# A change to a kernel

A Trainium2 kernel in raw Bass. Each change is traced through the code before it is run; then its result is given, and at the end why.

## The inputs

From the reference program:

~~~python
kernel_name = 'mk_cond_seq_d2_seqx_r8_71e28d'
~~~

The reference program's inputs, by name, type and shape:

~~~text
x: float32 [4, 256, 256]
cond_2048: float32 [4, 256]
mask_1x1xSxS_ff0: float32 [1, 1, 256, 256]
L0_cond_W_ada: float32 [512, 256]
L0_cond_b_ada: float32 [512]
L0_cond_Wq: float32 [256, 256]
L0_cond_Wkd: float32 [64, 256]
L0_cond_Wku: float32 [64, 64]
L0_cond_Wvu: float32 [64, 64]
L0_cond_Wo: float32 [256, 256]
L1_cond_Wqkv: float32 [768, 256]
L1_cond_q_bias: float32 [256]
L1_cond_v_bias: float32 [256]
L1_cond_scale_mul_log: float32 [1, 16, 1, 1]
L1_cond_Wproj: float32 [256, 256]
L1_cond_bproj: float32 [256]
L1_cond_Wada: float32 [1536, 256]
L1_cond_bada: float32 [1536]
L1_cond_Wfc1: float32 [1024, 256]
L1_cond_bfc1: float32 [1024]
L1_cond_Wfc2: float32 [256, 1024]
L1_cond_bfc2: float32 [256]
~~~

## The kernel

This version passes the check below. Parts that the changes do not touch are left out, as marked.

~~~python
import concourse.bass as bass
from concourse import mybir
from contextlib import ExitStack
B, T, C = 4, 256, 256
P = 128
NT, NC = T // P, C // P
H, D, HKV = 16, 16, 4
GROUP = 4
NG = H // GROUP
HID = 4 * C
NF = HID // P
SLOT = 64
STACK = 3 * D
KVW = HKV * D
QK0 = C + KVW
W0 = C + 2 * KVW
NEG = -1e30
LOWEST = -3e38
LN0_EPS, LN1_EPS = 1e-5, 1e-6
ADA0, ADA1 = 4, 8
NADA = ADA0 + ADA1
SB = 0
TB, NTB = 2, 3
OB = 5
MB = 6
XB = 7
S_USES = (3, 4)
S_ALL = (S_USES[0] * NG, S_USES[1] * NG)
FILL_ORDER = ((4, 0, 1, 2, 3), (0, 4, 1, 5, 2, 6, 3, 7))
FILL_BANK = ((7, 0, 1, 2, 3), (7, 0, 1, 2, 3, 4, 0, 1))
FILL_DVE = ((2, 4), (2, 4, 6))
FILLS = (5, 8)
N_DVE = (len(FILL_DVE[0]), len(FILL_DVE[1]))
N_ACT = (FILLS[0] - N_DVE[0], FILLS[1] - N_DVE[1])
QKV_USES = (2, 3)
GB = (2, 3, 4, 6)
SEQ_A, SEQ_P = (8, 9), (13, 25, 3)
def build(nc, x, condT, w_adaT, w_ada1T, b_adaT, b_gamma, wqT, wkd, wkuvT, woT, wqkvT, q_bias, v_bias,
          scale_log, wprojT, bproj, wfc1T, bfc1T, wfc2T, bfc2, bias_q, bias_k, ident_d, rope_d, hide_q_d,
          hide_k_d, sel_d, out):
    f32, f32r, bf16 = mybir.dt.float32, mybir.dt.float32r, mybir.dt.bfloat16
    ALU, ACT, AX = mybir.AluOpType, mybir.ActivationFunctionType, mybir.AxisListType
    ctx = ExitStack()
    with ctx:
        def sb(name, shape, dt=f32):
            return ctx.enter_context(nc.sbuf_tensor(name, shape, dt))
        def sem(name):
            return ctx.enter_context(nc.semaphore(name))
# ... lines 49 to 56 left out
        wo_sb = sb("wo_sb", [P, NC, C])
        wqkv_sb = sb("wqkv_sb", [P, NC, 3 * C])
        wproj_sb = sb("wproj_sb", [P, NC, C])
# ... lines 60 to 65 left out
        ident = sb("ident", [P, P])
        ident_b = sb("ident_b", [P, P], bf16)
        ident_r = sb("ident_r", [P, P], f32r)
        rope = sb("rope", [P, NT, 2, D])
        hide_f = sb("hide_f", [P, 2, 384])
        hide_q = sb("hide_q", [P, 384], bf16)
        hide_k = sb("hide_k", [P, 384], bf16)
        sel_f = sb("sel_f", [2 * GROUP, GROUP, P])
        sel = sb("sel", [2 * GROUP, GROUP, P], f32r)
        bias_f = sb("bias_f", [P, 2, NT, T])
        bias_hi = sb("bias_hi", [P, 2, NT, T], f32r)
        bias_lo = sb("bias_lo", [P, 2, NT, T], f32r)
# ... lines 78 to 107 left out
        qkT = [qkT1[:, 0:(H + HKV) // 2, :], qkT1[:]]
# ... lines 109 to 111 left out
        m_parts = sb("m_parts", [P, NG, NT, GROUP, 2])
        mT = sb("mT", [2 * GROUP, 2, 3 * P], f32r)
        prob = sb("prob", [P, 2, GROUP, 2 * T])
        oT_raw = sb("oT_raw", [P, T])
        den = sb("den", [P, NT, GROUP])
        o = sb("o", [P, NT, C])
        oT = sb("oT", [P, NC, T])
        scaled = sb("scaled", [P, NT, C])
        gT = prob[:].rearrange("p a h q -> p (a h q)")[:, 0:NF * T].rearrange("p (f q) -> p f q", f=NF)
        ps = ctx.enter_context(nc.psum_tensor("ps", [P, 8, 512], f32))
# ... lines 122 to 125 left out
        x_first, x_rest = sem("x_first"), sem("x_rest")
        def per_layer(name, n=2):
            return [sem(f"{name}{L}") for L in range(n)]
        pre_seq, xn_ready, xnT_done = per_layer("pre_seq", 3), per_layer("xn_ready", 3), per_layer("xnT_done", 3)
        var_ready, rstd_ready, hT_ready = per_layer("var_ready", 3), per_layer("rstd_ready", 3), per_layer("hT_ready", 3)
        qkv_done, raw_ready, v_ready = per_layer("qkv_done"), per_layer("raw_ready"), per_layer("v_ready")
        biased_ready, stack_ready = sem("biased_ready"), per_layer("stack_ready")
        fill_done, fill_act, fill_dve = per_layer("fill_done"), per_layer("fill_act"), per_layer("fill_dve")
        att_seq = per_layer("att_seq")
        s_done, max_done, m_ready = per_layer("s_done"), per_layer("max_done"), per_layer("m_ready")
        mT_done, mT_ready = per_layer("mT_done"), per_layer("mT_ready")
        st_done, exp_done, av_done = per_layer("st_done"), per_layer("exp_done"), per_layer("av_done")
        oT_evac, otr_done, o_ready = per_layer("oT_evac"), per_layer("otr_done"), per_layer("o_ready")
        oc_done, oc_ready = per_layer("oc_done"), per_layer("oc_ready")
        proj_done, x_ready = per_layer("proj_done"), per_layer("x_ready")
# ... lines 141 to 143 left out
        COND_IN, CONSTS_IN, LATE_IN = 5 * 16, 11 * 16, 11 * 16
# ... lines 145 to 152 left out
        def _(sp):
            sp.dma_start(condT_sb[:], condT.rearrange("(k p) b -> p k b", p=P)).then_inc(cond_in, 16)
            sp.dma_start(xs[:, 0], x_v[0]).then_inc(x_first, 16)
            sp.dma_start(ident[:], ident_d).then_inc(consts_in, 16)
            sp.dma_start(w_ada_sb[:], wide(w_adaT)).then_inc(cond_in, 16)
            sp.dma_start(w_ada1_sb[:], wide(w_ada1T)).then_inc(cond_in, 16)
# ... lines 159 to 221 left out
        def _(act):
            act.dma_start(scale_sb[:], rows(scale_log)).then_inc(late_in, 16)
            act.dma_start(wqkv_sb[:, 0, :], wqkvT[0:P, :]).then_inc(late_in, 16)
            act.dma_start(wqkv_sb[:, 1, :], wqkvT[P:C, :]).then_inc(late_in, 16)
            act.dma_start(qv_bias_sb[:, 0], rows(q_bias)).then_inc(late_in, 16)
            act.dma_start(qv_bias_sb[:, 1], rows(v_bias)).then_inc(late_in, 16)
            act.dma_start(out_bias_sb[:, 0], rows(bproj)).then_inc(late_in, 16)
            act.dma_start(out_bias_sb[:, 1], rows(bfc2)).then_inc(late_in, 16)
            act.dma_start(wproj_sb[:], wide(wprojT)).then_inc(late_in, 16)
            act.dma_start(bfc1_sb[:], bfc1T).then_inc(late_in, 16)
            act.dma_start(wfc1_sb[:], wide(wfc1T)).then_inc(late_in, 16)
            act.dma_start(wfc2_sb[:], wide(wfc2T)).then_inc(late_in, 16)
            act.wait_ge(cond_in, COND_IN)
            nc.scalar.activation(silu_e[:], condT_sb[:], ACT.Exp, scale=-1.0).then_inc(silu_exp, 1)
            act.wait_ge(sm_min, 1)
            nc.scalar.activation(sm[:], sm_l[:], ACT.Exp).then_inc(sm_ready, 1)
            def modulate(u, L):
                act.wait_ge(xnT_done[L], u + 1)
                at_scale = (0, ADA0, ADA0 + 2)[L]
                at_shift = (2, ADA0 + 4, ADA0 + 6)[L]
                for c in range(NC):
                    nc.scalar.activation(hT[:, c, :], ps[:, XB, c * T:(c + 1) * T], ACT.Identity,
                                         bias=ada_now[:, at_shift + c:at_shift + c + 1],
                                         scale=ada_now[:, at_scale + c:at_scale + c + 1]).then_inc(hT_ready[L], 1)
            def take_qkv(u, L, n):
                act.wait_ge(qkv_done[L], u * QKV_USES[L] + n + 1)
                if L == 0:
                    nc.scalar.activation(vraw[:, n, 0:KVW], ps[:, XB, QK0:W0], ACT.Copy)
                    ins = nc.scalar.activation(qk[:, n, 0:QK0], ps[:, XB, 0:QK0], ACT.Copy)
                elif n < NT:
                    ins = nc.scalar.activation(qk[:, n, :], ps[:, XB, :], ACT.Copy)
                else:
                    ins = nc.scalar.activation(vraw[:].rearrange("p t c -> p (t c)"), ps[:, XB, :], ACT.Copy)
                ins.then_inc(raw_ready[L], 1)
            def take_fills(u, L):
                for n in range(FILLS[L]):
                    if n not in FILL_DVE[L]:
                        blk = 2 * FILL_ORDER[L][n]
                        act.wait_ge(fill_done[L], u * FILLS[L] + n + 1)
                        nc.scalar.activation(qkT[L][:, blk:blk + 2, :].rearrange("p j t -> p (j t)"),
                                             ps[:, FILL_BANK[L][n], :], ACT.Copy).then_inc(fill_act[L], 1)
            def prepare(u, L):
                modulate(u, L)
                for n in range(QKV_USES[L]):
                    take_qkv(u, L, n)
                take_fills(u, L)
            def attention(i, L, u, LN):
                cols = 3 * P if L == 0 else 2 * T
                width = 3 * P if L == 0 else T
                for g in range(NG):
                    act.wait_ge(mT_done[L], i * NG + g + 1)
                    nc.scalar.activation(mT[:, g % 2, 0:width], ps[0:2 * GROUP, MB, 0:width],
                                         ACT.Copy).then_inc(mT_ready[L], 1)
                    if g >= 1 and LN < 2 and g <= QKV_USES[LN]:
                        take_qkv(u, LN, g - 1)
                    for j in range(GROUP):
                        n = GROUP * g + j
                        if j == 0 and g >= 2:
                            act.wait_ge(av_done[L], i * NG + g - 1)
                        act.wait_ge(st_done[L], i * H + n + 1)
                        nc.scalar.activation(prob[:, g % 2, j, 0:cols], ps[:, TB + n % NTB, 0:cols], ACT.Exp,
                                             scale=D ** -0.5 if L == 0 else 1.0).then_inc(exp_done[L], 1)
                    if g == 0:
                        modulate(u, LN)
                    else:
                        take_outputs(i, L, g - 1)
                if LN < 2:
                    take_fills(u, LN)
                take_outputs(i, L, NG - 1)
                act.wait_ge(oc_done[L], i + 1)
                nc.scalar.activation(oT[:].rearrange("p c t -> p (c t)"), ps[:, MB, :],
                                     ACT.Copy).then_inc(oc_ready[L], 1)
            def take_outputs(i, L, g):
                act.wait_ge(av_done[L], i * NG + g + 1)
                nc.scalar.activation(oT_raw[:], ps[:, OB, 0:T], ACT.Copy).then_inc(oT_evac[L], 1)
            def mlp(i, last):
                for f in range(NF):
                    act.wait_ge(fc1_done, i * NF + f + 1)
                    nc.scalar.activation(gT[:, f, :], ps[:, GB[f % len(GB)], 0:T], ACT.Gelu_apprx_tanh,
                                         bias=bfc1_sb[:, f:f + 1]).then_inc(gelu_done, 1)
                if not last:
                    modulate(i + 1, 2)
            prepare(0, 0)
            with act.Fori(0, B - 1) as i:
                attention(i, 0, i + 1, 0)
            attention(B - 1, 0, 0, 1)
            with act.Fori(0, B - 1) as i:
                attention(i, 1, i + 1, 1)
            attention(B - 1, 1, 0, 2)
            with act.Fori(0, B - 1) as i:
                mlp(i, False)
            mlp(B - 1, True)
        @block.vector
        def _(dve):
            def chain(sem, u, per):
                n = [0]
                def step(ins):
                    n[0] += 1
                    ins.then_inc(sem, 1)
                    dve.wait_ge(sem, u * per + n[0])
                def finish():
                    assert n[0] == per, (sem, n[0], per)
                return step, finish
            setup = [0]
            def done(ins):
                setup[0] += 1
                ins.then_inc(dve_setup, 1)
                dve.wait_ge(dve_setup, setup[0])
            dve.wait_ge(silu_exp, 1)
            done(nc.vector.tensor_scalar(silu_d[:], silu_e[:], 1.0, None, ALU.add))
            done(nc.vector.reciprocal(silu_r[:], silu_d[:]))
            done(nc.vector.tensor_tensor(siluT[:], condT_sb[:], silu_r[:], ALU.mult))
            nc.vector.tensor_copy(silu_b[:], siluT[:].unsqueeze(3).to_broadcast([P, NC, B, P])).then_inc(silu_ready, 1)
            dve.wait_ge(consts_in, CONSTS_IN)
            nc.vector.tensor_copy(ident_b[:], ident[:]).then_inc(setup_dve, 1)
            nc.vector.tensor_copy(ident_r[:], ident[:]).then_inc(setup_dve, 1)
            nc.vector.tensor_copy(hide_q[:], hide_f[:, 0, :]).then_inc(setup_dve, 1)
            nc.vector.tensor_copy(hide_k[:], hide_f[:, 1, :]).then_inc(setup_dve, 1)
            nc.vector.tensor_copy(sel[:], sel_f[:]).then_inc(setup_dve, 1)
            done(nc.vector.tensor_scalar(bias_f[:], bias_f[:], LOWEST, None, ALU.max))
            done(nc.vector.tensor_copy(bias_hi[:], bias_f[:]))
            nc.vector.tensor_tensor(bias_lo[:], bias_f[:], bias_hi[:].bitcast(f32), ALU.subtract).then_inc(setup_dve, 1)
            dve.wait_ge(late_in, LATE_IN)
            nc.vector.tensor_scalar(sm_l[:], scale_sb[:], 4.605170185988092, None, ALU.min).then_inc(sm_min, 1)
# ... lines 346 to 375 left out
            def norm_apply(u, L):
                dve.wait_ge(rstd_ready[L], u + 1)
                for t in range(NT):
                    nc.vector.tensor_scalar(xn[:, t, :], xs[:, u, t, :], mv[:, t, 0:1], rstd[:, t:t + 1],
                                            ALU.subtract, ALU.mult).then_inc(xn_ready[L], 1)
# ... lines 381 to 387 left out
            def rope_stack(u, t, step):
                nh = H + HKV
                dve.wait_ge(raw_ready[0], u * QKV_USES[0] + t + 1)
                xv = qk[:, t, 0:QK0].rearrange("p (h d) -> p h d", d=D)
                av = qk_a[:, t, 0:QK0].rearrange("p (h d) -> p h d", d=D)
                bv = qk_b[:, t, 0:QK0].rearrange("p (h d) -> p h d", d=D)
                cos = rope[:, t, 0, :].unsqueeze(1).to_broadcast([P, nh, D])
                nc.vector.tensor_tensor(av, xv, cos, ALU.mult)
                for lo, hi in ((0, D // 2), (D // 2, 0)):
                    sin = rope[:, t, 1, lo:lo + D // 2].unsqueeze(1).to_broadcast([P, nh, D // 2])
                    last = nc.vector.tensor_tensor(bv[:, :, lo:lo + D // 2], xv[:, :, hi:hi + D // 2], sin, ALU.mult)
                step(last)
                step(nc.vector.tensor_tensor(av, av, bv, ALU.add))
                for a in range(2):
                    src_q = qk_a[:, t, 0:C].rearrange("p (g a r d) -> p g a r d", a=2, r=4, d=D)[:, :, a]
                    dst_q = stack[0][:, t, 0:H, :].rearrange("p (g r a) s -> p g r a s", a=2, r=4)[:, :, :, a, :]
                    put_stack(step, src_q, lambda at: dst_q[:, :, :, at * D:(at + 1) * D], 2, 1)
                src_k = qk_a[:, t, C:QK0].rearrange("p (h d) -> p h d", d=D)
                put_stack(step, src_k, slots(0, t, H, HKV), 1, 2).then_inc(stack_ready[0], 1)
            def head_squares(u, t, step):
                dve.wait_ge(biased_ready, u * NT + t + 1)
                step(nc.vector.tensor_tensor(qk_a[:, t, :], qk[:, t, :], qk[:, t, :], ALU.mult))
                step(nc.vector.tensor_reduce(ss[:, t, :], qk_a[:, t, :].rearrange("p (h d) -> p h d", d=D),
                                             AX.X, ALU.add))
# ... lines 412 to 422 left out
            def norm_stack(t, step):
                step(nc.vector.tensor_tensor(
                    qk_b[:, t, :].rearrange("p (h d) -> p h d", d=D), qk[:, t, :].rearrange("p (h d) -> p h d", d=D),
                    rs[:, t, :].unsqueeze(2).to_broadcast([P, 2 * H, D]), ALU.mult))
                src_q = qk_b[:, t, 0:C].rearrange("p (h d) -> p h d", d=D)
                src_k = qk_b[:, t, C:2 * C].rearrange("p (h d) -> p h d", d=D)
                put_stack(step, src_q, slots(1, t, 0, H), 2, 1)
                put_stack(step, src_k, slots(1, t, H, H), 1, 2).then_inc(stack_ready[1], 1)
            def take_fills(u, L):
                for n in FILL_DVE[L]:
                    blk = 2 * FILL_ORDER[L][n]
                    dve.wait_ge(fill_done[L], u * FILLS[L] + n + 1)
                    nc.vector.tensor_copy(qkT[L][:, blk:blk + 2, :],
                                          ps[:, FILL_BANK[L][n], :].rearrange("p (j t) -> p j t", j=2))\
                        .then_inc(fill_dve[L], 1)
            def maxima(i, L, g, step):
                for n in range(S_USES[L]):
                    s = S_USES[L] * g + n
                    dve.wait_ge(s_done[L], i * S_ALL[L] + s + 1)
                    heads, t, nh = score_use(L, g, n)
                    nc.vector.tensor_reduce(negmax[:, heads:heads + nh, t],
                                            ps[:, SB + s % 2, :].rearrange("p (h k) -> p h k", h=nh),
                                            AX.X, ALU.max, negate=True).then_inc(max_done[L], 1)
                dve.wait_ge(max_done[L], i * S_ALL[L] + S_USES[L] * (g + 1))
                nm = negmax[:, GROUP * g:GROUP * (g + 1), :].rearrange("p h t -> p t h")
                step(nc.vector.tensor_copy(m_parts[:, g, :, :, 0].bitcast(f32r), nm))
                nc.vector.tensor_tensor(m_parts[:, g, :, :, 1], nm, m_parts[:, g, :, :, 0],
                                        ALU.subtract).then_inc(m_ready[L], 1)
            def divide(i, L, g, step):
                dve.wait_ge(otr_done[L], i * NG + g + 1)
                ov = ps[:, MB, 0:2 * P].rearrange("p (t h s) -> p t h s", t=NT, h=GROUP)
                step(nc.vector.reciprocal(den[:], ov[:, :, :, D]))
                for t in range(NT):
                    og = o[:, t, g * GROUP * D:(g + 1) * GROUP * D]
                    ogv, ovv = og.rearrange("p (h d) -> p h d", d=D), ov[:, t, :, 0:D]
                    dv = den[:, t, :].unsqueeze(2).to_broadcast([P, GROUP, D])
                    if L == 1:
                        ogv = og.rearrange("p (b a d) -> p a b d", a=2, d=D)
                        ovv = ovv.rearrange("p (a b) d -> p a b d", a=2)
                        dv = den[:, t, :].rearrange("p (a b) -> p a b", a=2).unsqueeze(3).to_broadcast([P, 2, 2, D])
                    last = nc.vector.tensor_tensor(ogv, ovv, dv, ALU.mult)
                last.then_inc(o_ready[L], 1)
            def residual(i, L, step):
                if L == 1:
                    dve.wait_ge(xb_ready[1], i + 1)
                dve.wait_ge(proj_done[L], i + 1)
                new = ps[:, OB, :].rearrange("p (t c) -> p t c", t=NT)
                if L == 1:
                    step(nc.vector.tensor_tensor(
                        scaled[:], new, gamma[:, i, 0, :].unsqueeze(1).to_broadcast([P, NT, C]), ALU.mult))
                    new = scaled[:]
                for t in range(NT):
                    nc.vector.tensor_tensor(xs[:, i, t, :], xs[:, i, t, :], new[:, t, :],
                                            ALU.add).then_inc(x_ready[L], 1)
            def prepare(u, L):
                step, finish = chain(pre_seq[L], u, SEQ_P[L])
                norm_stats(u, L, step)
                norm_apply(u, L)
                for t in range(NT):
                    rope_stack(u, t, step)
                take_fills(u, L)
                finish()
            def attention(i, L, u, LN):
                step, finish = chain(att_seq[L], i, SEQ_A[L])
                pre, pre_finish = chain(pre_seq[LN], u, SEQ_P[LN])
                maxima(i, L, 0, step)
                norm_stats(u, LN, pre)
                maxima(i, L, 1, step)
                norm_apply(u, LN)
                maxima(i, L, 2, step)
                if LN == 0:
                    rope_stack(u, 0, pre)
                if LN == 1:
                    head_squares(u, 0, pre)
                maxima(i, L, 3, step)
                divide(i, L, 0, step)
                if LN == 0:
                    rope_stack(u, 1, pre)
                divide(i, L, 1, step)
                if LN == 1:
                    head_squares(u, 1, pre)
                    head_norms(pre)
                    norm_stack(0, pre)
                    norm_stack(1, pre)
                divide(i, L, 2, step)
                if LN < 2:
                    take_fills(u, LN)
                divide(i, L, 3, step)
                residual(i, L, step)
                finish()
                pre_finish()
            def mlp(i, last):
                if not last:
                    pre, pre_finish = chain(pre_seq[2], i + 1, SEQ_P[2])
                    norm_stats(i + 1, 2, pre)
                    norm_apply(i + 1, 2)
                    pre_finish()
                dve.wait_ge(xb_ready[2], i + 1)
                for t in range(NT):
                    dve.wait_ge(fc2_done, i * NT + t + 1)
                    nc.vector.tensor_tensor(scaled[:, t, :], ps[:, SB + t, 0:C], gamma[:, i, 1, :], ALU.mult)\
                        .then_inc(scaled_ready[2], 1)
                    dve.wait_ge(scaled_ready[2], i * NT + t + 1)
                    nc.vector.tensor_tensor(xs[:, i, t, :], scaled[:, t, :], xs[:, i, t, :],
                                            ALU.add).then_inc(y_ready, 1)
            dve.wait_ge(x_first, 16)
            prepare(0, 0)
            dve.wait_ge(x_rest, 16)
            with dve.Fori(0, B - 1) as i:
                attention(i, 0, i + 1, 0)
            attention(B - 1, 0, 0, 1)
            with dve.Fori(0, B - 1) as i:
                attention(i, 1, i + 1, 1)
            attention(B - 1, 1, 0, 2)
            with dve.Fori(0, B - 1) as i:
                mlp(i, False)
            mlp(B - 1, True)
        @block.tensor
        def _(pe):
# ... lines 542 to 566 left out
            def transposed_norm(u, L):
                for t in range(NT):
                    pe.wait_ge(xn_ready[L], u * NT + t + 1)
                    for c in range(NC):
                        last = tr(ps[:, XB, c * T + t * P:c * T + (t + 1) * P], xn[:, t, c * P:(c + 1) * P], ident[:])
                last.then_inc(xnT_done[L], 1)
            def project_qkv(u, L, n):
                if n == 0:
                    pe.wait_ge(hT_ready[L], u * NC + NC)
                else:
                    pe.wait_ge(raw_ready[L], u * QKV_USES[L] + n)
                w = w0_sb if L == 0 else wqkv_sb
                if L == 0:
                    parts = ((n, 0, 0, W0),)
                elif n < NT:
                    parts = ((n, 0, 0, 2 * C),)
                else:
                    parts = tuple((t, t * C, 2 * C, 3 * C) for t in range(NT))
                for t, col, n0, n1 in parts:
                    for c in range(NC):
                        last = mm(ps[:, XB, col:col + n1 - n0], hT[:, c, t * P:(t + 1) * P], w[:, c, n0:n1],
                                  start=c == 0, stop=c == NC - 1)
                last.then_inc(qkv_done[L], 1)
            def transposed_stacks(u, L, n, before):
                if n == 0:
                    pe.wait_ge(stack_ready[L], u * NT + NT)
                    pe.wait_ge(raw_ready[L], (u + 1) * QKV_USES[L])
                    if before is not None:
                        pe.wait_ge(max_done[before[0]], (before[1] + 1) * S_ALL[before[0]])
                if n == 3 and before is not None:
                    pe.wait_ge(exp_done[before[0]], (before[1] + 1) * H)
                if n in (6, 7):
                    if n == 6:
                        pe.wait_ge(fill_act[L], u * N_ACT[L] + 2)
                    else:
                        pe.wait_ge(fill_dve[L], u * N_DVE[L] + 1)
                for j in range(2):
                    blk = 2 * FILL_ORDER[L][n] + j
                    for t in range(NT):
                        last = tr(ps[:, FILL_BANK[L][n], j * T + t * P:j * T + (t + 1) * P],
                                  stack[L][:, t, 2 * blk:2 * blk + 2, :].rearrange("p h s -> p (h s)"), ident[:])
                last.then_inc(fill_done[L], 1)
            def place(L, h):
                h = head_at(L, h)
                if L == 0:
                    return (h // 8) * 4 + h % 4, H // 2 + h // 8, SLOT * ((h // 4) % 2)
                return h // 2, H // 2 + h // 2, SLOT * (h % 2)
            def scores(i, L, g):
                for n in range(S_USES[L]):
                    s = S_USES[L] * g + n
                    if s >= 2:
                        pe.wait_ge(max_done[L], i * S_ALL[L] + s - 1)
                    bank = ps[:, SB + s % 2, :]
                    heads, t, nh = score_use(L, g, n)
                    keys = P if L == 0 and t == 0 else T
                    if L == 0:
                        hide = hide_q[:, 0:P] if t == 0 else hide_q[:, P:3 * P]
                        mm(bank, ident_b[:], hide.unsqueeze(1).to_broadcast([P, nh, keys]), start=True, stop=False)
                    else:
                        for j, part in enumerate((bias_hi, bias_lo)):
                            mm(bank, ident_r[:], part[:, 0, t, :].unsqueeze(1).to_broadcast([P, nh, keys]),
                               start=j == 0, stop=False)
                    for j in range(nh):
                        qb, kb, half = place(L, heads + j)
                        last = mm(bank[:, j * keys:(j + 1) * keys],
                                  qkT[L][half:half + STACK, qb, t * P:(t + 1) * P],
                                  qkT[L][half:half + STACK, kb, 0:keys], start=False, stop=j == nh - 1)
                    last.then_inc(s_done[L], 1)
            def transposed_maxima(i, L, g):
                pe.wait_ge(m_ready[L], i * NG + g + 1)
                if g >= 3:
                    pe.wait_ge(o_ready[L], i * NG + g - 2)
                for at, t in enumerate((0, 1, 1) if L == 0 else (0, 1)):
                    last = tr(ps[0:2 * GROUP, MB, at * P:(at + 1) * P],
                              m_parts[:, g, t].rearrange("p h a -> p (h a)"), ident[:])
                last.then_inc(mT_done[L], 1)
            def scores_T(i, L, g):
                pe.wait_ge(mT_ready[L], i * NG + g + 1)
                for j in range(GROUP):
                    n = GROUP * g + j
                    if n >= NTB:
                        pe.wait_ge(exp_done[L], i * H + n - NTB + 1)
                    qb, kb, half = place(L, n)
                    bank = ps[:, TB + n % NTB, :]
                    if L == 0:
                        mm(bank[:, 0:3 * P], ident_b[:], hide_k[:], start=True, stop=False)
                        mm(bank[:, 0:3 * P], sel[:, j, :], mT[:, g % 2, :], start=False, stop=False)
                        spans = ((0, 0, 0, T), (1, T, P, T))
                    else:
                        for a, part in enumerate((bias_hi, bias_lo)):
                            mm(bank, ident_r[:], part[:, 1].rearrange("p t q -> p (t q)"), start=a == 0, stop=False)
                        mm(bank, sel[:, j, :], mT[:, g % 2, 0:T].unsqueeze(1).to_broadcast([2 * GROUP, 2, T]),
                           start=False, stop=False)
                        spans = ((0, 0, 0, T), (1, T, 0, T))
                    for kt, col, q0, q1 in spans:
                        last = mm(bank[:, col:col + q1 - q0], qkT[L][half:half + STACK, kb, kt * P:(kt + 1) * P],
                                  qkT[L][half:half + STACK, qb, q0:q1], start=False, stop=kt == 1)
                    last.then_inc(st_done[L], 1)
            def outputs(i, L, g):
                if g == 0:
                    pe.wait_ge(v_ready[L], i + 1)
                else:
                    pe.wait_ge(oT_evac[L], i * NG + g)
                pe.wait_ge(exp_done[L], i * H + GROUP * (g + 1))
                for kt in range(2):
                    q0 = P if L == 0 and kt == 1 else 0
                    for j in range(GROUP):
                        vh = g if L == 0 else head_at(L, GROUP * g + j)
                        last = mm(ps[2 * D * j:2 * D * (j + 1), OB, q0:T], vaug[L][:, kt, vh, :],
                                  prob[:, g % 2, j, kt * T:kt * T + T - q0], start=kt == 0, stop=kt == 1)
                last.then_inc(av_done[L], 1)
            def transposed_outputs(i, L, g):
                pe.wait_ge(oT_evac[L], i * NG + g + 1)
                pe.wait_ge(mT_ready[L], i * NG + min(g + 3, NG))
                if g >= 1:
                    pe.wait_ge(o_ready[L], i * NG + g)
                for t in range(NT):
                    last = tr(ps[:, MB, t * P:(t + 1) * P], oT_raw[:, t * P:(t + 1) * P], ident[:])
                last.then_inc(otr_done[L], 1)
            def prepare(u, L):
                transposed_norm(u, L)
                for n in range(QKV_USES[L]):
                    project_qkv(u, L, n)
                for n in range(FILLS[L]):
                    transposed_stacks(u, L, n, None)
            def attention(i, L, u, LN):
                pe.wait_ge(fill_act[L], (i + 1) * N_ACT[L])
                pe.wait_ge(fill_dve[L], (i + 1) * N_DVE[L])
                scores(i, L, 0)
                for g in range(NG):
                    if g + 1 < NG:
                        scores(i, L, g + 1)
                    transposed_maxima(i, L, g)
                    if g >= 2:
                        transposed_outputs(i, L, g - 2)
                    if g >= 1 and LN < 2 and g <= QKV_USES[LN]:
                        project_qkv(u, LN, g - 1)
                    scores_T(i, L, g)
                    if g == 0:
                        transposed_norm(u, LN)
                    else:
                        outputs(i, L, g - 1)
                fills = FILLS[LN] if LN < 2 else 0
                transposed_outputs(i, L, NG - 2)
                for n in range(0, min(fills, 3)):
                    transposed_stacks(u, LN, n, (L, i))
                outputs(i, L, NG - 1)
                for n in range(3, fills):
                    transposed_stacks(u, LN, n, (L, i))
                transposed_outputs(i, L, NG - 1)
                pe.wait_ge(o_ready[L], i * NG + NG)
                for c in range(NC):
                    for t in range(NT):
                        last = tr(ps[:, MB, c * T + t * P:c * T + (t + 1) * P], o[:, t, c * P:(c + 1) * P], ident[:])
                last.then_inc(oc_done[L], 1)
                pe.wait_ge(oc_ready[L], i + 1)
                w = wo_sb if L == 0 else wproj_sb
                for t in range(NT):
                    for c in range(NC):
                        last = mm(ps[:, OB, t * C:(t + 1) * C], oT[:, c, t * P:(t + 1) * P], w[:, c, :],
                                  start=c == 0, stop=c == NC - 1)
                last.then_inc(proj_done[L], 1)
            def mlp(i, last_one):
                pe.wait_ge(hT_ready[2], i * NC + NC)
                for f in range(NF):
                    if f >= len(GB):
# ... lines 733 to 746 left out
                                  start=f == 0, stop=f == NF - 1)
                    last.then_inc(fc2_done, 1)
            prepare(0, 0)
            with pe.Fori(0, B - 1) as i:
                attention(i, 0, i + 1, 0)
            attention(B - 1, 0, 0, 1)
            with pe.Fori(0, B - 1) as i:
                attention(i, 1, i + 1, 1)
            attention(B - 1, 1, 0, 2)
            with pe.Fori(0, B - 1) as i:
                mlp(i, False)
            mlp(B - 1, True)
def score_use(L, g, n):
    if L == 0:
        return (GROUP * g, 0, GROUP) if n == 0 else (GROUP * g + 2 * (n - 1), 1, 2)
    return GROUP * g + 2 * (n // 2), n % 2, 2
def head_at(L, n):
    return n if L == 0 else n // GROUP * GROUP + (0, 2, 1, 3)[n % GROUP]
def kernel(x, cond_2048, mask_1x1xSxS_ff0, L0_cond_W_ada, L0_cond_b_ada, L0_cond_Wq, L0_cond_Wkd, L0_cond_Wku,
# ... lines 766 to 781 left out
    hide = np.where(hidden, np.float32(NEG), np.float32(0.0)).astype(np.float32)
    hide_q = np.concatenate([hide[0:P, 0:P], hide[P:T, :]], 1)
    hide_k = np.concatenate([hide.T[0:P, :], hide.T[P:T, P:T]], 1)
    sel = np.zeros((2 * GROUP, GROUP, P), np.float32)
# ... lines 786 to 819 left out
    aps = {n: nc.dram_tensor("in_" + n, a.shape, mybir.dt.from_np(a.dtype), kind="ExternalInput").ap()
           for n, a in arrays.items()}
    out = nc.dram_tensor("out_0", (B, T, C), mybir.dt.float32, kind="ExternalOutput").ap()
# ... lines 823 to 826 left out
~~~

## The check

Each version is built for the chip and then run in the instruction-level simulator with its race detector on. The run must end, and the outputs must be finite and agree with the reference within bounds. A version can fail by a data race, a semaphore race, a deadlock, NaN or inf, wrong values, a read of memory that it has not written, or a refusal by the build. The simulator fills memory that was never written with NaN and refuses most reads of bytes that still belong to an earlier tile. The race detector takes semaphore waits and drains, with what follows from them, as order. Queue order serves between TensorE's matmuls and transposes, except in the row-tile case below; on another engine it does not order a compute instruction's write after an earlier compute instruction's read, whatever the distance. It also counts as data races, when nothing orders them, two engines on one PSUM bank and 32-partition quadrant, reads included; two matmuls from different row tiles of one tiling mode into one bank and quadrant; and two Pool instructions in which different Q7 cores both read or both write the same 16 partitions, the cores being counted from each operand's start partition. A wait on an engine's compute instruction covers its earlier compute instructions. Most reads of SBUF or PSUM bytes last written under another tensor's name are refused, padding included.

## Change 1, to the kernel above

~~~diff
--- before.py
+++ after.py
@@ -34,7 +34,7 @@
 N_ACT = (FILLS[0] - N_DVE[0], FILLS[1] - N_DVE[1])
 QKV_USES = (2, 3)
 GB = (2, 3, 4, 6)
-SEQ_A, SEQ_P = (8, 9), (13, 25, 3)
+SEQ_A, SEQ_F, SEQ_P = (7, 7), (1, 2), (13, 25, 3)
 def build(nc, x, condT, w_adaT, w_ada1T, b_adaT, b_gamma, wqT, wkd, wkuvT, woT, wqkvT, q_bias, v_bias,
           scale_log, wprojT, bproj, wfc1T, bfc1T, wfc2T, bfc2, bias_q, bias_k, ident_d, rope_d, hide_q_d,
           hide_k_d, sel_d, out):
@@ -131,7 +131,7 @@
         qkv_done, raw_ready, v_ready = per_layer("qkv_done"), per_layer("raw_ready"), per_layer("v_ready")
         biased_ready, stack_ready = sem("biased_ready"), per_layer("stack_ready")
         fill_done, fill_act, fill_dve = per_layer("fill_done"), per_layer("fill_act"), per_layer("fill_dve")
-        att_seq = per_layer("att_seq")
+        att_seq, fin_seq = per_layer("att_seq"), per_layer("fin_seq")
         s_done, max_done, m_ready = per_layer("s_done"), per_layer("max_done"), per_layer("m_ready")
         mT_done, mT_ready = per_layer("mT_done"), per_layer("mT_ready")
         st_done, exp_done, av_done = per_layer("st_done"), per_layer("exp_done"), per_layer("av_done")
@@ -253,8 +253,8 @@
                 else:
                     ins = nc.scalar.activation(vraw[:].rearrange("p t c -> p (t c)"), ps[:, XB, :], ACT.Copy)
                 ins.then_inc(raw_ready[L], 1)
-            def take_fills(u, L):
-                for n in range(FILLS[L]):
+            def take_fills(u, L, fills):
+                for n in fills:
                     if n not in FILL_DVE[L]:
                         blk = 2 * FILL_ORDER[L][n]
                         act.wait_ge(fill_done[L], u * FILLS[L] + n + 1)
@@ -264,10 +264,16 @@
                 modulate(u, L)
                 for n in range(QKV_USES[L]):
                     take_qkv(u, L, n)
-                take_fills(u, L)
-            def attention(i, L, u, LN):
+                take_fills(u, L, range(FILLS[L]))
+            def take_projected(i, L):
+                act.wait_ge(oc_done[L], i + 1)
+                nc.scalar.activation(oT[:].rearrange("p c t -> p (c t)"), ps[:, MB, :],
+                                     ACT.Copy).then_inc(oc_ready[L], 1)
+            def attention(i, L, before, u, LN):
                 cols = 3 * P if L == 0 else 2 * T
                 width = 3 * P if L == 0 else T
+                if before is not None:
+                    take_projected(before[1], before[0])
                 for g in range(NG):
                     act.wait_ge(mT_done[L], i * NG + g + 1)
                     nc.scalar.activation(mT[:, g % 2, 0:width], ps[0:2 * GROUP, MB, 0:width],
@@ -286,11 +292,10 @@
                     else:
                         take_outputs(i, L, g - 1)
                 if LN < 2:
-                    take_fills(u, LN)
+                    take_fills(u, LN, range(0, 3))
                 take_outputs(i, L, NG - 1)
-                act.wait_ge(oc_done[L], i + 1)
-                nc.scalar.activation(oT[:].rearrange("p c t -> p (c t)"), ps[:, MB, :],
-                                     ACT.Copy).then_inc(oc_ready[L], 1)
+                if LN < 2:
+                    take_fills(u, LN, range(3, FILLS[LN]))
             def take_outputs(i, L, g):
                 act.wait_ge(av_done[L], i * NG + g + 1)
                 nc.scalar.activation(oT_raw[:], ps[:, OB, 0:T], ACT.Copy).then_inc(oT_evac[L], 1)
@@ -302,12 +307,15 @@
                 if not last:
                     modulate(i + 1, 2)
             prepare(0, 0)
-            with act.Fori(0, B - 1) as i:
-                attention(i, 0, i + 1, 0)
-            attention(B - 1, 0, 0, 1)
-            with act.Fori(0, B - 1) as i:
-                attention(i, 1, i + 1, 1)
-            attention(B - 1, 1, 0, 2)
+            attention(0, 0, None, 1, 0)
+            with act.Fori(1, B - 1) as i:
+                attention(i, 0, (0, i - 1), i + 1, 0)
+            attention(B - 1, 0, (0, B - 2), 0, 1)
+            attention(0, 1, (0, B - 1), 1, 1)
+            with act.Fori(1, B - 1) as i:
+                attention(i, 1, (1, i - 1), i + 1, 1)
+            attention(B - 1, 1, (1, B - 2), 0, 2)
+            take_projected(B - 1, 1)
             with act.Fori(0, B - 1) as i:
                 mlp(i, False)
             mlp(B - 1, True)
@@ -435,14 +443,15 @@
                     nc.vector.tensor_copy(qkT[L][:, blk:blk + 2, :],
                                           ps[:, FILL_BANK[L][n], :].rearrange("p (j t) -> p j t", j=2))\
                         .then_inc(fill_dve[L], 1)
-            def maxima(i, L, g, step):
-                for n in range(S_USES[L]):
+            def maxima(i, L, g, uses):
+                for n in uses:
                     s = S_USES[L] * g + n
                     dve.wait_ge(s_done[L], i * S_ALL[L] + s + 1)
                     heads, t, nh = score_use(L, g, n)
                     nc.vector.tensor_reduce(negmax[:, heads:heads + nh, t],
                                             ps[:, SB + s % 2, :].rearrange("p (h k) -> p h k", h=nh),
                                             AX.X, ALU.max, negate=True).then_inc(max_done[L], 1)
+            def cut_maxima(i, L, g, step):
                 dve.wait_ge(max_done[L], i * S_ALL[L] + S_USES[L] * (g + 1))
                 nm = negmax[:, GROUP * g:GROUP * (g + 1), :].rearrange("p h t -> p t h")
                 step(nc.vector.tensor_copy(m_parts[:, g, :, :, 0].bitcast(f32r), nm))
@@ -482,19 +491,36 @@
                     rope_stack(u, t, step)
                 take_fills(u, L)
                 finish()
-            def attention(i, L, u, LN):
+            def finishing(i, L):
+                step, finish = chain(fin_seq[L], i, SEQ_F[L])
+                def last_residual():
+                    residual(i, L, step)
+                    finish()
+                return lambda: divide(i, L, NG - 1, step), last_residual
+            def attention(i, L, before, u, LN):
                 step, finish = chain(att_seq[L], i, SEQ_A[L])
                 pre, pre_finish = chain(pre_seq[LN], u, SEQ_P[LN])
-                maxima(i, L, 0, step)
+                uses = S_USES[L]
+                if before is not None:
+                    last_divide, last_residual = finishing(before[1], before[0])
+                    last_divide()
+                maxima(i, L, 0, range(uses))
+                cut_maxima(i, L, 0, step)
                 norm_stats(u, LN, pre)
-                maxima(i, L, 1, step)
+                maxima(i, L, 1, range(0, 2))
                 norm_apply(u, LN)
-                maxima(i, L, 2, step)
+                maxima(i, L, 1, range(2, uses))
+                cut_maxima(i, L, 1, step)
+                if before is not None:
+                    last_residual()
+                maxima(i, L, 2, range(uses))
+                cut_maxima(i, L, 2, step)
                 if LN == 0:
                     rope_stack(u, 0, pre)
                 if LN == 1:
                     head_squares(u, 0, pre)
-                maxima(i, L, 3, step)
+                maxima(i, L, 3, range(uses))
+                cut_maxima(i, L, 3, step)
                 divide(i, L, 0, step)
                 if LN == 0:
                     rope_stack(u, 1, pre)
@@ -504,11 +530,9 @@
                     head_norms(pre)
                     norm_stack(0, pre)
                     norm_stack(1, pre)
-                divide(i, L, 2, step)
                 if LN < 2:
                     take_fills(u, LN)
-                divide(i, L, 3, step)
-                residual(i, L, step)
+                divide(i, L, 2, step)
                 finish()
                 pre_finish()
             def mlp(i, last):
@@ -528,12 +552,17 @@
             dve.wait_ge(x_first, 16)
             prepare(0, 0)
             dve.wait_ge(x_rest, 16)
-            with dve.Fori(0, B - 1) as i:
-                attention(i, 0, i + 1, 0)
-            attention(B - 1, 0, 0, 1)
-            with dve.Fori(0, B - 1) as i:
-                attention(i, 1, i + 1, 1)
-            attention(B - 1, 1, 0, 2)
+            attention(0, 0, None, 1, 0)
+            with dve.Fori(1, B - 1) as i:
+                attention(i, 0, (0, i - 1), i + 1, 0)
+            attention(B - 1, 0, (0, B - 2), 0, 1)
+            attention(0, 1, (0, B - 1), 1, 1)
+            with dve.Fori(1, B - 1) as i:
+                attention(i, 1, (1, i - 1), i + 1, 1)
+            attention(B - 1, 1, (1, B - 2), 0, 2)
+            last_divide, last_residual = finishing(B - 1, 1)
+            last_divide()
+            last_residual()
             with dve.Fori(0, B - 1) as i:
                 mlp(i, False)
             mlp(B - 1, True)
@@ -611,27 +640,26 @@
                 if L == 0:
                     return (h // 8) * 4 + h % 4, H // 2 + h // 8, SLOT * ((h // 4) % 2)
                 return h // 2, H // 2 + h // 2, SLOT * (h % 2)
-            def scores(i, L, g):
-                for n in range(S_USES[L]):
-                    s = S_USES[L] * g + n
-                    if s >= 2:
-                        pe.wait_ge(max_done[L], i * S_ALL[L] + s - 1)
-                    bank = ps[:, SB + s % 2, :]
-                    heads, t, nh = score_use(L, g, n)
-                    keys = P if L == 0 and t == 0 else T
-                    if L == 0:
-                        hide = hide_q[:, 0:P] if t == 0 else hide_q[:, P:3 * P]
-                        mm(bank, ident_b[:], hide.unsqueeze(1).to_broadcast([P, nh, keys]), start=True, stop=False)
-                    else:
-                        for j, part in enumerate((bias_hi, bias_lo)):
-                            mm(bank, ident_r[:], part[:, 0, t, :].unsqueeze(1).to_broadcast([P, nh, keys]),
-                               start=j == 0, stop=False)
-                    for j in range(nh):
-                        qb, kb, half = place(L, heads + j)
-                        last = mm(bank[:, j * keys:(j + 1) * keys],
-                                  qkT[L][half:half + STACK, qb, t * P:(t + 1) * P],
-                                  qkT[L][half:half + STACK, kb, 0:keys], start=False, stop=j == nh - 1)
-                    last.then_inc(s_done[L], 1)
+            def scores(i, L, g, n):
+                s = S_USES[L] * g + n
+                if s >= 2:
+                    pe.wait_ge(max_done[L], i * S_ALL[L] + s - 1)
+                bank = ps[:, SB + s % 2, :]
+                heads, t, nh = score_use(L, g, n)
+                keys = P if L == 0 and t == 0 else T
+                if L == 0:
+                    hide = hide_q[:, 0:P] if t == 0 else hide_q[:, P:3 * P]
+                    mm(bank, ident_b[:], hide.unsqueeze(1).to_broadcast([P, nh, keys]), start=True, stop=False)
+                else:
+                    for j, part in enumerate((bias_hi, bias_lo)):
+                        mm(bank, ident_r[:], part[:, 0, t, :].unsqueeze(1).to_broadcast([P, nh, keys]),
+                           start=j == 0, stop=False)
+                for j in range(nh):
+                    qb, kb, half = place(L, heads + j)
+                    last = mm(bank[:, j * keys:(j + 1) * keys],
+                              qkT[L][half:half + STACK, qb, t * P:(t + 1) * P],
+                              qkT[L][half:half + STACK, kb, 0:keys], start=False, stop=j == nh - 1)
+                last.then_inc(s_done[L], 1)
             def transposed_maxima(i, L, g):
                 pe.wait_ge(m_ready[L], i * NG + g + 1)
                 if g >= 3:
@@ -640,28 +668,28 @@
                     last = tr(ps[0:2 * GROUP, MB, at * P:(at + 1) * P],
                               m_parts[:, g, t].rearrange("p h a -> p (h a)"), ident[:])
                 last.then_inc(mT_done[L], 1)
-            def scores_T(i, L, g):
-                pe.wait_ge(mT_ready[L], i * NG + g + 1)
-                for j in range(GROUP):
-                    n = GROUP * g + j
-                    if n >= NTB:
-                        pe.wait_ge(exp_done[L], i * H + n - NTB + 1)
-                    qb, kb, half = place(L, n)
-                    bank = ps[:, TB + n % NTB, :]
-                    if L == 0:
-                        mm(bank[:, 0:3 * P], ident_b[:], hide_k[:], start=True, stop=False)
-                        mm(bank[:, 0:3 * P], sel[:, j, :], mT[:, g % 2, :], start=False, stop=False)
-                        spans = ((0, 0, 0, T), (1, T, P, T))
-                    else:
-                        for a, part in enumerate((bias_hi, bias_lo)):
-                            mm(bank, ident_r[:], part[:, 1].rearrange("p t q -> p (t q)"), start=a == 0, stop=False)
-                        mm(bank, sel[:, j, :], mT[:, g % 2, 0:T].unsqueeze(1).to_broadcast([2 * GROUP, 2, T]),
-                           start=False, stop=False)
-                        spans = ((0, 0, 0, T), (1, T, 0, T))
-                    for kt, col, q0, q1 in spans:
-                        last = mm(bank[:, col:col + q1 - q0], qkT[L][half:half + STACK, kb, kt * P:(kt + 1) * P],
-                                  qkT[L][half:half + STACK, qb, q0:q1], start=False, stop=kt == 1)
-                    last.then_inc(st_done[L], 1)
+            def scores_T(i, L, g, j):
+                n = GROUP * g + j
+                if j == 0:
+                    pe.wait_ge(mT_ready[L], i * NG + g + 1)
+                if n >= NTB:
+                    pe.wait_ge(exp_done[L], i * H + n - NTB + 1)
+                qb, kb, half = place(L, n)
+                bank = ps[:, TB + n % NTB, :]
+                if L == 0:
+                    mm(bank[:, 0:3 * P], ident_b[:], hide_k[:], start=True, stop=False)
+                    mm(bank[:, 0:3 * P], sel[:, j, :], mT[:, g % 2, :], start=False, stop=False)
+                    spans = ((0, 0, 0, T), (1, T, P, T))
+                else:
+                    for a, part in enumerate((bias_hi, bias_lo)):
+                        mm(bank, ident_r[:], part[:, 1].rearrange("p t q -> p (t q)"), start=a == 0, stop=False)
+                    mm(bank, sel[:, j, :], mT[:, g % 2, 0:T].unsqueeze(1).to_broadcast([2 * GROUP, 2, T]),
+                       start=False, stop=False)
+                    spans = ((0, 0, 0, T), (1, T, 0, T))
+                for kt, col, q0, q1 in spans:
+                    last = mm(bank[:, col:col + q1 - q0], qkT[L][half:half + STACK, kb, kt * P:(kt + 1) * P],
+                              qkT[L][half:half + STACK, qb, q0:q1], start=False, stop=kt == 1)
+                last.then_inc(st_done[L], 1)
             def outputs(i, L, g):
                 if g == 0:
                     pe.wait_ge(v_ready[L], i + 1)
@@ -689,43 +717,57 @@
                     project_qkv(u, L, n)
                 for n in range(FILLS[L]):
                     transposed_stacks(u, L, n, None)
-            def attention(i, L, u, LN):
+            def gathered_outputs(i, L):
+                pe.wait_ge(o_ready[L], i * NG + NG)
+                for c in range(NC):
+                    for t in range(NT):
+                        last = tr(ps[:, MB, c * T + t * P:c * T + (t + 1) * P], o[:, t, c * P:(c + 1) * P], ident[:])
+                last.then_inc(oc_done[L], 1)
+            def project_outputs(i, L):
+                pe.wait_ge(oc_ready[L], i + 1)
+                w = wo_sb if L == 0 else wproj_sb
+                for t in range(NT):
+                    for c in range(NC):
+                        last = mm(ps[:, OB, t * C:(t + 1) * C], oT[:, c, t * P:(t + 1) * P], w[:, c, :],
+                                  start=c == 0, stop=c == NC - 1)
+                last.then_inc(proj_done[L], 1)
+            def attention(i, L, before, u, LN):
+                uses = S_USES[L]
+                if before is not None:
+                    transposed_outputs(before[1], before[0], NG - 1)
                 pe.wait_ge(fill_act[L], (i + 1) * N_ACT[L])
                 pe.wait_ge(fill_dve[L], (i + 1) * N_DVE[L])
-                scores(i, L, 0)
+                for n in range(uses):
+                    if n == uses - 1 and before is not None:
+                        gathered_outputs(before[1], before[0])
+                    scores(i, L, 0, n)
                 for g in range(NG):
-                    if g + 1 < NG:
-                        scores(i, L, g + 1)
+                    if g == 0 and before is not None:
+                        pe.wait_ge(oc_ready[before[0]], before[1] + 1)
                     transposed_maxima(i, L, g)
+                    if g == 0 and before is not None:
+                        project_outputs(before[1], before[0])
+                    if g >= 1 and LN < 2 and g <= QKV_USES[LN]:
+                        project_qkv(u, LN, g - 1)
                     if g >= 2:
                         transposed_outputs(i, L, g - 2)
-                    if g >= 1 and LN < 2 and g <= QKV_USES[LN]:
-                        project_qkv(u, LN, g - 1)
-                    scores_T(i, L, g)
+                    for j in range(GROUP):
+                        if g + 1 < NG and j < uses:
+                            scores(i, L, g + 1, j)
+                        scores_T(i, L, g, j)
                     if g == 0:
                         transposed_norm(u, LN)
                     else:
+                        if g == 1 and before is not None:
+                            pe.wait_ge(x_ready[before[0]], (before[1] + 1) * NT)
                         outputs(i, L, g - 1)
                 fills = FILLS[LN] if LN < 2 else 0
-                transposed_outputs(i, L, NG - 2)
                 for n in range(0, min(fills, 3)):
                     transposed_stacks(u, LN, n, (L, i))
                 outputs(i, L, NG - 1)
                 for n in range(3, fills):
                     transposed_stacks(u, LN, n, (L, i))
-                transposed_outputs(i, L, NG - 1)
-                pe.wait_ge(o_ready[L], i * NG + NG)
-                for c in range(NC):
-                    for t in range(NT):
-                        last = tr(ps[:, MB, c * T + t * P:c * T + (t + 1) * P], o[:, t, c * P:(c + 1) * P], ident[:])
-                last.then_inc(oc_done[L], 1)
-                pe.wait_ge(oc_ready[L], i + 1)
-                w = wo_sb if L == 0 else wproj_sb
-                for t in range(NT):
-                    for c in range(NC):
-                        last = mm(ps[:, OB, t * C:(t + 1) * C], oT[:, c, t * P:(t + 1) * P], w[:, c, :],
-                                  start=c == 0, stop=c == NC - 1)
-                last.then_inc(proj_done[L], 1)
+                transposed_outputs(i, L, NG - 2)
             def mlp(i, last_one):
                 pe.wait_ge(hT_ready[2], i * NC + NC)
                 for f in range(NF):
@@ -747,12 +789,17 @@
                                   start=f == 0, stop=f == NF - 1)
                     last.then_inc(fc2_done, 1)
             prepare(0, 0)
-            with pe.Fori(0, B - 1) as i:
-                attention(i, 0, i + 1, 0)
-            attention(B - 1, 0, 0, 1)
-            with pe.Fori(0, B - 1) as i:
-                attention(i, 1, i + 1, 1)
-            attention(B - 1, 1, 0, 2)
+            attention(0, 0, None, 1, 0)
+            with pe.Fori(1, B - 1) as i:
+                attention(i, 0, (0, i - 1), i + 1, 0)
+            attention(B - 1, 0, (0, B - 2), 0, 1)
+            attention(0, 1, (0, B - 1), 1, 1)
+            with pe.Fori(1, B - 1) as i:
+                attention(i, 1, (1, i - 1), i + 1, 1)
+            attention(B - 1, 1, (1, B - 2), 0, 2)
+            transposed_outputs(B - 1, 1, NG - 1)
+            gathered_outputs(B - 1, 1)
+            project_outputs(B - 1, 1)
             with pe.Fori(0, B - 1) as i:
                 mlp(i, False)
             mlp(B - 1, True)
~~~

### Trace

1. Hunks in order.
- Constants: `SEQ_A` becomes (7, 7), and `SEQ_F = (1, 2)` is new.
- Semaphores: `fin_seq`, one per layer.
- ACT: `take_fills` takes a range. `take_projected` (MB to `oT`, `oc_ready`) moves to the head of the next `attention`. Fills are split 0–2 and 3 onward around `take_outputs(i, L, NG - 1)`. Iteration 0 is peeled from the loops.
- DVE: `maxima` splits into `maxima` and `cut_maxima`. `finishing` carries divide 3 and the residual into the next `attention`. `take_fills` moves ahead of divide 2.
- PE: `scores` and `scores_T` become per-use and are interleaved. `gathered_outputs` (MB) and `project_outputs` (OB) are deferred. `project_qkv` precedes `transposed_outputs(g-2)`. `transposed_outputs(i, L, NG - 2)` moves from before the last `outputs` to the end of `attention`, and `transposed_outputs(.., NG - 1)` moves to the head of the next one.

2. Do the chain counts match the asserts? `attention` steps 4 times in `cut_maxima` and 3 times in divides 0–2, giving 7 for both layers. `finishing` steps once for divide 3, plus once in `residual` when L == 1, giving 1 and 2. The constants agree. The `fin_seq` base is `before[1] * SEQ_F`, with items 0..3 in order, so the waits count correctly.

3. Head of PE `attention`, with before = (L, i-1). `transposed_outputs(.., 3)` waits for `oT_evac` at 4 in that item, `mT_ready` at 4 and `o_ready` at 3. Divide 2, the previous MB reader, is covered by that last wait. `gathered_outputs` waits for `o_ready` at 4, which comes from `last_divide`, the first DVE work of the same attention. Its `otr_done` is already produced by PE, so there is no cycle here. The last score use needs `max_done`, and those maxima follow `last_divide`. This also closes.

4. Is MB overwritten by `transposed_maxima(0)` before ACT copies it to `oT`? PE executes `pe.wait_ge(oc_ready[before[0]], before[1] + 1)` first. ACT's `take_projected` stands ahead of its first `mT_done` wait, so order is kept. `oT` being rewritten while an older projection reads it is closed as well: the awaited `oc_done` is on a PE instruction later than that projection.

5. OB: `project_outputs` writes bank 5 after `oT_evac` reached 4 for the previous item, which step 3 awaited. DVE's residual reads the bank after `cut_maxima(1)`. PE waits at g == 1 for `x_ready` at `(before[1] + 1) * NT` ahead of `outputs(i, L, 0)`. Does DVE reach the residual before that wait? It needs the scores of group 1, which are issued inside the g == 0 loop. For L == 0 those are s = 3, 4, 5, and s = 5 waits for `max_done` at 4, i.e. s = 3, taken in `maxima(.., 1, range(0, 2))`. No cycle appears. The internals of `norm_stats` and the Pool code are left out.

6. Interleaved scores: `j < uses` issues all 3 uses for L0 and all 4 for L1, since GROUP is 4. `scores_T(g, 0)` still waits for `mT_ready` at g+1, so the next `transposed_maxima` cannot overwrite MB under ACT's copy. At g == 3, `transposed_maxima` waits for `o_ready` at 1, from divide 0, whose `otr_done` came at g == 2. DVE places that divide after all of `maxima(3)`, and those scores were issued at g == 2. Closed.

7. Fill ordering: for LN == 1, PE fill 6 waits for 2 ACT fills (n = 0, 1), both in ACT's `range(0, 3)`, and fill 7 waits for 1 DVE fill. DVE now takes its fills before divide 2, and PE issues the fills before `transposed_outputs(2)`, so the two orders agree.

8. `oT_raw` is a single buffer, `sb("oT_raw", [P, T])`, refilled by every `take_outputs`: `nc.scalar.activation(oT_raw[:], ps[:, OB, 0:T], ACT.Copy)` after `av_done` reaches `i * NG + g + 1`. Does the transpose of group g-1 always precede the refill for group g?
- g = 1: PE issues `transposed_outputs(0)` in loop trip 2, then `outputs(1)`. ACT waits for `av_done` at 2, a later PE instruction, so the read is ordered before the refill.
- g = 2: trip 3 has `transposed_outputs(1)`, then `outputs(2)`. Ordered.
- g = 3: the tail now runs fills 0–2, `outputs(i, L, 3)`, the remaining fills, then `transposed_outputs(i, L, 2)`.

9. Following g = 3 for item 0, layer 0. `outputs(0, 0, 3)` waits for `oT_evac` at 3 (group 2 is in `oT_raw`) and raises `av_done` to 4. ACT, after fills 0–2, passes `act.wait_ge(av_done[L], i * NG + g + 1)` at 4 and writes group 3 into `oT_raw`. Meanwhile PE still has fills 3 and 4 and then `transposed_outputs(0, 0, 2)`, which reads `oT_raw` for group 2.

10. Could some wait order that read and that write? `transposed_outputs(2)` waits for `oT_evac` at 3 (group 2's copy, not the fourth), `mT_ready` at 4 and `o_ready` at 2. ACT's write waits only for `av_done`, raised before the transpose is issued, and for earlier fills. `otr_done` is awaited by DVE alone. The Trainium skill's architecture overview says the engines run in parallel and synchronise only through semaphores, so TensorE queue order does not bind ACT. PE fill 3 waits for `exp_done`, not for ACT's refill. The read and the write are therefore unordered in both directions.

11. Consequence: the transpose may read group 3, or a mixture, in place of group 2, and divide 2 would then store wrong heads. The access recurs in every attention. With LN == 2 there are no fills and the two instructions stand even closer. The former position, ahead of `outputs(i, L, NG - 1)`, gave the order through `av_done`; that order went with the move.

12. Remaining places. `prob` slots: ACT has waited for `av_done` at 4 before the next attention's exponentials. `o`: divide 0 of the next item follows an `otr_done` that is later on PE than `gathered_outputs`. `den`: each later `otr_done` follows a PE wait on the earlier `o_ready`. For `xs`, the residual of item 3 in layer 0 runs in `attention(0, 1, ...)`, ahead of that item's layer-1 norm in `attention(2, 1, ...)`. No fault is found in these.

13. Forecast: every wait traced can be met, so the run should reach the end of the first attention. There the ACT write of `oT_raw` for group 3 and the TensorE read for group 2 have nothing between them. Wrong values may follow, but the unordered pair exists on every schedule and the race detector should meet it first.

Verdict before the run: it fails with a data race (chance of passing: 3 in 100).

### Result

The version failed with a data race.

~~~text
RaceCondition: Single-core race (core 0)
WRITE(oT_raw) without proper synchronization with prior op READ(oT_raw) which is PE instruction #247, but this WRITE is only synchronized with PE instructions through #238.
Prior Instruction I-2444 :  PE Matmult wait:S[o_ready0]>=2 out=[dt.float32@ps_set+3072:[[4096, 128], [1, 128]]] in=[dt.float32@ident_set:[[128, 128], [1, 128]], dt.float32@oT_raw_set:[[256, 128], [1, 128]]] start_tensor_calc=True stop_tensor_calc=True is_transpose=True tile_size=(128, 128) tile_position=(0, 0) 
Current Instruction I-316 : ACT Activation wait:S[av_done0]>=4 out=[dt.float32@oT_raw_set:[[256, 128], [1, 256]]] in=[dt.float32@ps_set+2560:[[4096, 128], [1, 256]], 0, 1, 0] func=ActivationFunctionType.Copy  update:S[oT_evac0]++1
~~~

## Trying a fix

Steps 9 and 10 found it: the ACT write that waits for `av_done0` at 4 is the group-3 refill of `oT_raw`; PE #247 is the group-2 transpose, and #238 ends `outputs(0, 0, 3)`. Returning that transpose ahead of `outputs` restores the order.

~~~diff
--- before.py
+++ after.py
@@ -765,8 +765,8 @@
                 for n in range(0, min(fills, 3)):
                     transposed_stacks(u, LN, n, (L, i))
+                transposed_outputs(i, L, NG - 2)
                 outputs(i, L, NG - 1)
                 for n in range(3, fills):
                     transposed_stacks(u, LN, n, (L, i))
-                transposed_outputs(i, L, NG - 2)
             def mlp(i, last_one):
                 pe.wait_ge(hT_ready[2], i * NC + NC)
~~~

`av_done` at 4 now comes from a PE instruction after the group-2 read, so the refill is ordered. The transpose waits for `oT_evac` at 3, `mT_ready` at 4 and `o_ready` at 2; divide 1 needs no later fill, so no cycle forms. Divide 2 still reads MB before the next writer, which waits for `o_ready` at 3. Remaining risk lies in left-out Pool and norm code that the deferred residual touches. Chance of passing: 87 in 100.

The patched version passed the check.

The run confirms that the moved transpose closes the pair and that no cycle follows; the patched version was not run on a chip. It cures the fault by taking back part of one move of the change: group 2's transpose stays behind fills 0 to 2 but no longer runs behind `outputs(i, L, NG - 1)` and the late fills, so those now stand behind its `o_ready` wait. The forecast left the Pool and norm code open as unprinted.

## Why change 1 failed

The deciding rule comes from the check: a write after another engine's read needs an order by semaphore waits or drains, direct or through what follows from them, and, of TensorE's own matmuls and transposes, a wait on one covers only that instruction and earlier ones. With one slot, the read must therefore be, or precede, an instruction that the refill waits for.

On a chip, results could be wrong: the Trainium skill's architecture overview calls unsynchronised concurrent access a real hazard. The failing version's values were not seen.

The trace in hindsight. Steps 8 to 10 decided it and hold: they walked the `oT_raw` refills group by group. Step 5 left the `norm_stats` internals and the Pool code open as unprinted. The patched version keeps the rest of the change, so its pass under the check supports what steps 2 to 7 and 12 closed: chain counts, MB and OB reuse, the deferred projection, the fill order, and `prob`, `o`, `den` and `xs`. Of step 7, only the placing of all fills before `transposed_outputs(2)` is not kept, since fills 3 onward now follow it. No second fault was named.

To carry over. When a consumer on one engine is moved behind the instruction whose semaphore releases the next refill of its single buffer, check whether any wait of the refilling engine still covers that read, directly or through other waits; if none does, restore the order, let the refill wait for the read, or give the buffer a further slot and check its reuse again.
